# A change to a kernel

A Trainium2 kernel in raw Bass. Each change is traced through the code before it is run; then its result is given, and at the end why.

## The inputs

The reference program's inputs, by name, type and shape:

~~~text
L0_attn_x: float32 [8, 2048, 512]
L0_attn_Wq: float32 [512, 512]
L0_attn_Wk: float32 [512, 512]
L0_attn_Wv: float32 [512, 512]
L0_attn_Wo: float32 [512, 512]
L0_attn_Wg: float32 [512, 512]
L0_attn_Wb: float32 [512, 16]
L0_attn_cq_w: float32 [512, 4]
L0_attn_cq_b: float32 [512]
L0_attn_ck_w: float32 [512, 4]
L0_attn_ck_b: float32 [512]
L0_attn_cv_w: float32 [512, 4]
L0_attn_cv_b: float32 [512]
L0_attn_nw: float32 [32]
L0_ffn_weight: float32 [512, 512]
L0_ffn_bias: float32 [512]
~~~

## The kernel

This version passes the check below. Parts that the changes do not touch are left out, as marked.

~~~python
from contextlib import ExitStack
import concourse.bass as bass
from concourse import mybir
F32 = mybir.dt.float32
U32 = mybir.dt.uint32
ALU = mybir.AluOpType
ACT = mybir.ActivationFunctionType
AX_X = mybir.AxisListType.X
P = 128
D = 512
C = 32
H4 = P // C
Q4 = D // P
G = 256
NC = G // C
NT = G // P
TAPS = 4
BATCH = 8
# ... lines 19 to 27 left out
    def __init__(self, sem, per, first_group=0):
        self.sem, self.per = sem, per
        self.credit = (SLACK + first_group) * per
    def after(self, group, n):
        k, c = group
        return k * (2 * self.per) + ((c + SLACK) * self.per + n)
def back(group, n):
    return (group[0], group[1] - n)
def parity(group):
    return group[1] % 2
def index(group):
    return group[0] * 2 + group[1]
def build(nc, x, Wq, Wk, Wv, Wo, Wg, Wb, cq_w, cq_b, ck_w, ck_b, cv_w, cv_b, nw, Wf, bias, out):
    groups = x.shape[0] * x.shape[1] // G
    with ExitStack() as ctx:
        def sb(name, shape, dt=F32):
            return ctx.enter_context(nc.sbuf_tensor(name, [P] + shape, dt))
        signals = []
        def signal(name, per, first_group=0):
            s = Signal(ctx.enter_context(nc.semaphore(name)), per, first_group)
            signals.append(s)
            return s
        def sem(name):
            return ctx.enter_context(nc.semaphore(name))
# ... lines 52 to 54 left out
        w_b = sb("w_b", [Q4, P])
# ... lines 56 to 63 left out
        x_in = sb("x_in", [NT, D])
# ... lines 65 to 68 left out
        beta = sb("beta", [Q4, NC])
        raw = [sb(f"raw{p}", [2, TAPS - 1 + G]) for p in range(2)]
        acc = [sb(f"acc{p}", [2, G]) for p in range(2)]
        hist = sb("hist", [BATCH, 3, Q4, TAPS - 1])
        kq = [sb(f"kq{p}", [2, Q4, G]) for p in range(2)]
# ... lines 74 to 80 left out
        neg_b = [sb(f"neg_b{p}", [Q4, NC]) for p in range(2)]
# ... lines 82 to 84 left out
        p_t = [sb(f"p_t{p}", [Q4, NC, C]) for p in range(2)]
        k_tok = [sb(f"k_tok{p}", [Q4, NC, C]) for p in range(2)]
        v_tok = sb("v_tok", [Q4, NC, C])
        a_v = [sb(f"a_v{p}", [Q4, NC, C]) for p in range(2)]
        inv = sb("inv", [C, C])
        outer = sb("outer", [16 * 16])
        inv_t = sb("inv_t", [Q4 * NC, C])
        state_all = sb("state_all", [BATCH, Q4, C])
        state = [sb(f"state{p}", [Q4, C]) for p in range(2)]
# ... lines 94 to 96 left out
        gate = [sb(f"gate{p}", [Q4, G]) for p in range(2)]
        o_tok = [sb(f"o_tok{p}", [NC, Q4, C]) for p in range(2)]
# ... lines 99 to 103 left out
        x_res = sb("x_res", [NT, D])
        y_sb = sb("y_sb", [NT, D])
        x_1 = [sb(f"x_1{p}", [NT, D]) for p in range(2)]
        z_q = sb("z_q", [NT, D])
# ... lines 108 to 114 left out
        f_sb = sb("f_sb", [NT, D])
        norms = ["ln1", "lny", "ln2", "lnf"]
        bn = {n: sb("bn_" + n, [NT, 6]) for n in norms}
        mv = {n: sb("mv_" + n, [NT, 2]) for n in norms}
        ve = {n: sb("ve_" + n, [NT]) for n in norms}
        rstd = {n: sb("rstd_" + n, [NT]) for n in norms}
        shift = {n: sb("shift_" + n, [NT]) for n in norms}
        bank = [ctx.enter_context(nc.psum_tensor(f"bank{b}", [P, D], F32)) for b in range(BANKS)]
        chain_ps = ctx.enter_context(nc.psum_tensor("chain_ps", [P, D], F32))
        o_ps = [ctx.enter_context(nc.psum_tensor(f"o_ps{p}", [P, D], F32)) for p in range(2)]
# ... lines 125 to 133 stand in the diff
        gram_full = signal("gram_full", 4)
        gate_full = signal("gate_full", 2)
        z_full = signal("z_full", NC, -1)
        u_full = signal("u_full", NC, -1)
        s_full = signal("s_full", NC, -1)
        o_full = signal("o_full", NC, -1)
# ... lines 140 to 151 left out
        y_made = signal("y_made", 2, -2)
# ... lines 153 to 155 left out
        scales_made = signal("scales_made", 8)
        gram_made = signal("gram_made", 8)
        ktok_made = signal("ktok_made", 1)
        vtok_made = signal("vtok_made", 1)
# ... lines 160 to 167 stand in the diff
        o_stat = signal("o_stat", 3, -2)
        quant_made = signal("quant_made", 10, -3)
        f_made = signal("f_made", 2, -3)
        kscale_made = signal("kscale_made", 3)
# ... lines 172 to 174 left out
        x1_made = signal("x1_made", 2, -2)
        out_made = signal("out_made", 2, -3)
        held = sem("held")
        weights_in = sem("weights_in")
        init_pool = sem("init_pool")
        init_dve = sem("init_dve")
        wq_chain = sem("wq_chain")
# ... lines 182 to 194 stand in the diff
        emptied = {"beta": (tanh_made, 0, 1)}
        for n in range(2):
            emptied[f"x{n}"] = (xt_made, 0, n + 1)
            emptied[f"d{n}"] = (dt_made, 3, n + 1)
            emptied[f"f{n}"] = (f_made, 3, n + 1)
            emptied[f"y{n}"] = (y_made, 2, n + 1)
# ... lines 201 to 205 left out
        stage_of = {"x": "front", "b": "front", "k": "front", "q": "front", "v": "front",
                    "d": "last", "f": "last", "y": "tail", "g": "front"}
        def stage(name):
            return "front" if name.startswith("gram") else stage_of[name[0]]
        def bank_before(name, body, stages_by_body):
            n = order.index(name)
# ... lines 212 to 218 left out
        ALL = ("front", "back", "tail", "last")
        END = [("back", "tail", "last"), ("tail", "last"), ("last",)]
# ... lines 221 to 231 left out
        def rows(view, group):
            g = index(group)
            n = g % BATCH * steps_t + g // BATCH
            return view[n] if isinstance(n, int) else view[bass.ds(n, 1)].rearrange("o p s d -> (o p) s d")
        def slot(group):
            g = index(group) + BATCH
            n = g % BATCH
            return bass.ds(n, 1)
# ... lines 240 to 243 left out
        def _(sp):
# ... lines 245 to 247 left out
            sp.dma_start(x_in[:], rows(x_g, (0, 0))).then_inc(x_loaded.sem, 16)
            for name, w in zip("qkvg", (Wq, Wk, Wv, Wg)):
# ... lines 250 to 258 left out
            sp.dma_start(bias_row[:], bias.rearrange("(o n) -> o n", o=1).broadcast_to([P, D])).then_inc(weights_in, 16)
# ... lines 260 to 263 left out
            def load_next(i):
                sp.wait_ge(normed["ln1"].sem, normed["ln1"].after(i, 2))
                sp.dma_start(x_in[:], rows(x_g, (i[0], i[1] + 1))).then_inc(x_loaded.sem, 16)
            def load_residual(g):
                sp.wait_ge(x1_made.sem, x1_made.after(back(g, 1), 2))
                sp.dma_start(x_res[:], rows(x_g, g)).then_inc(res_loaded.sem, 16)
            def store(g):
                sp.wait_ge(out_made.sem, out_made.after(g, 2))
                sp.dma_start(rows(out_g, g), f_sb[:]).then_inc(stored.sem, 16)
# ... lines 273 to 291 left out
        def _(pe):
# ... lines 293 to 308 left out
            def turn_x(g, n, body, by_body):
                b = open_bank(f"x{n}", body, by_body)
                pe.wait_ge(normed["ln1"].sem, normed["ln1"].after(g, n + 1))
# ... lines 312 to 314 left out
            def project_beta(g, body, by_body):
                b = open_bank("beta", body, by_body)
                pe.wait_ge(xt_made.sem, xt_made.after(g, 2))
                for kc in range(Q4):
                    last = pe.matmul(b[:, 0:G], w_b[:, kc], x_t[:, kc], start=(kc == 0), stop=(kc == Q4 - 1))
# ... lines 320 to 332 left out
            def gram(q, g, body, by_body):
# ... lines 334 to 336 left out
                for c in range(NC):
                    for h in range(H4):
                        r = slice(C * h, C * h + C)
                        last = pe.matmul(b[r, c], kq[parity(g)][r, 0, q, C * c:C * c + C],
                                         kq[parity(g)][r, :, q, C * c:C * c + C], start=True, stop=True)
                last.then_inc(gram_full.sem, 1)
            def tiles(dst, lhs, rhs_of, first=None, stop=True):
                for q in range(Q4):
                    for h in range(H4):
                        r = slice(C * h, C * h + C)
                        start = True if first is None else (first and q == 0)
                        last = pe.matmul(dst[r, C * q:C * q + C], lhs(r, q), rhs_of(r, q), start=start, stop=stop,
                                         skip_group_check=first is not None)
                return last
# ... lines 351 to 356 stand in the diff
                key, st = kq[parity(g)], state[c % 2]
                tiles(chain_ps, lambda r, q: key[r, 0, q, C * c:C * c + C], lambda r, q: st[r, q]).then_inc(z_full.sem, 1)
                pe.wait_ge(o_made.sem, o_made.after(g, c - 1))
                pe.sem_inc(held, 1)
                tiles(o_ps[c % 2], lambda r, q: key[r, 1, q, C * c:C * c + C], lambda r, q: st[r, q], first=True, stop=False)
            def solve(g, c):
# ... lines 363 to 366 left out
                tiles(chain_ps, lambda r, q: inv_t[r, q * NC + c], lambda r, q: rhs[r, q]).then_inc(u_full.sem, 1)
            def update(g, c):
                pe.wait_ge(u_made.sem, u_made.after(g, c + 1))
                pe.sem_inc(held, 1)
                p = parity(g)
                tiles(chain_ps, lambda r, q: k_tok[p][r, q, c], lambda r, q: u_sb[r, q]).then_inc(s_full.sem, 1)
                tiles(o_ps[c % 2], lambda r, q: p_t[p][r, q, c], lambda r, q: u_sb[r, q], first=False).then_inc(o_full.sem, 1)
# ... lines 374 to 397 left out
            def body(i, stages, by_body):
                g0, g1, g2, g3 = (back(i, n) for n in range(4))
                for c in range(NC):
                    for n, step in enumerate((read_state, solve, update)):
                        if "back" in stages:
                            step(g1, c)
                        for item in plan[3 * c + n].split():
# ... lines 405 to 408 left out
                            if name == "beta":
# ... lines 410 to 414 left out
                            elif name[0] == "d":
                                turn_d(g3, int(name[1]), i, by_body)
                            elif name[0] == "f":
                                linear(g3, int(name[1]), kcs, i, by_body)
                            elif name[0] == "y":
                                project_out(g2, int(name[1]), kcs, i, by_body)
# ... lines 421 to 425 left out
        def _(act):
# ... lines 427 to 440 left out
            def beta_half_tanh(g):
                act.wait_ge(beta_full.sem, beta_full.after(g, 1))
                act.wait_ge(scales_made.sem, scales_made.after(back(g, 1), 1))
                act.activation(beta_tanh[:], bank[bank_no["beta"]][:, 0:G], ACT.Tanh, scale=0.5).then_inc(tanh_made.sem, 1)
# ... lines 445 to 449 left out
            def first_tap(g, item):
                t, half = item // 2, item % 2
                name = "kqv"[t] + str(half)
                b = bank[bank_no[name]][:].rearrange("p (m t) -> p m t", m=2)
                act.wait_ge(proj_full.sem, proj_full.after(g, item + 1))
                act.wait_ge(conv_made.sem, conv_made.after(g, 6 * (item - 1)))
                act.activation(raw[item % 2][:, :, TAPS - 1:TAPS - 1 + G], b, ACT.Copy).then_inc(raw_made.sem, 1)
                act.wait_ge(silu_made.sem, silu_made.after(g, item - 1))
                for m in range(2):
                    ch = 2 * half + m
                    act.activation(acc[item % 2][:, m], b[:, m], ACT.Identity, scale=conv_w[:, t, ch, TAPS - 1:TAPS],
                                   bias=conv_b[:, t, ch:ch + 1]).then_inc(tap_made.sem, 1)
            def silu(g, item):
                t, half = item // 2, item % 2
                act.wait_ge(conv_made.sem, conv_made.after(g, 6 * (item + 1)))
                if item == 0:
                    act.wait_ge(o_full.sem, o_full.after(back(g, 2), NC))
                if item == 4:
                    act.wait_ge(vtok_made.sem, vtok_made.after(back(g, 1), 1))
                dst = v_ch[:, 2 * half:2 * half + 2] if t == 2 else kq[parity(g)][:, t, 2 * half:2 * half + 2]
                act.activation(dst, acc[item % 2][:], ACT.Silu).then_inc(silu_made.sem, 1)
            def square_of(g, t):
                act.wait_ge(silu_made.sem, silu_made.after(g, 2 * t + 2))
                if t == 0:
                    act.wait_ge(o_stat.sem, o_stat.after(back(g, 2), 1))
                else:
                    act.wait_ge(scales_made.sem, scales_made.after(g, 3))
                act.activation(square[:].rearrange("p q c t -> p q (c t)"), kq[parity(g)][:, t], ACT.Square).then_inc(square_made.sem, 1)
            def gate_silu(g, half):
                act.wait_ge(gated.sem, gated.after(back(g, 2), 1))
                act.wait_ge(gate_full.sem, gate_full.after(g, half + 1))
                act.activation(gate[parity(g)][:, 2 * half:2 * half + 2],
                               bank[bank_no[f"g{half}"]][:].rearrange("p (m t) -> p m t", m=2), ACT.Silu).then_inc(gate_made.sem, 1)
            def move_o(g, c):
                if c == 0:
                    act.wait_ge(o_norm.sem, o_norm.after(back(g, 2), 2))
                act.wait_ge(o_full.sem, o_full.after(g, c + 1))
                act.activation(o_tok[parity(g)][:, c], o_ps[c % 2][:, 0:P].rearrange("p (q v) -> p q v", q=Q4), ACT.Copy).then_inc(o_made.sem, 1)
            def square_o(g):
                act.wait_ge(o_made.sem, o_made.after(g, NC))
                act.wait_ge(scales_made.sem, scales_made.after(last_front(back(g, -1)), 7))
                act.activation(square[:].rearrange("p a b v -> p (a b v)"),
                               o_tok[parity(g)][:].rearrange("p c q v -> p (c q v)"), ACT.Square).then_inc(osq_made.sem, 1)
            def move_y(g, n):
                act.wait_ge(x1_made.sem, x1_made.after(back(g, 1), n + 1))
                act.wait_ge(y_full.sem, y_full.after(g, n + 1))
                act.activation(y_sb[:, n], bank[bank_no[f"y{n}"]][:], ACT.Copy).then_inc(y_made.sem, 1)
            def norm_rows(name, g, dst, src):
                act.wait_ge(rstd_made[name].sem, rstd_made[name].after(g, 4))
                for n in range(NT):
                    act.activation(dst[:, n], src[:, n], ACT.Identity, scale=rstd[name][:, n:n + 1],
                                   bias=shift[name][:, n:n + 1]).then_inc(normed[name].sem, 1)
            def norm_x(g):
                act.wait_ge(xt_full.sem, xt_full.after(back(g, 1), 2))
                norm_rows("ln1", g, x_n, x_in)
            def norm_x1(g):
                act.wait_ge(quant_made.sem, quant_made.after(back(g, 1), 10))
                norm_rows("ln2", g, z_q, x_1[parity(g)])
            norm_x((0, 0))
            def body(i, stages, by_body):
                g0, g1, g2, g3 = (back(i, n) for n in range(4))
                front, rec, tail, end = (s in stages for s in ALL)
                if front:
                    move_x(g0, 0)
# ... lines 514 to 526 stand in the diff
                if front:
                    first_tap(g0, 2)
                    silu(g0, 1)
# ... lines 530 to 569 stand in the diff
                    norm_rows("lnf", g3, f_sb, f_sb)
                if rec:
                    move_o(g1, 7)
# ... lines 573 to 580 stand in the diff
            dve.drain().then_inc(init_dve, 1)
            dve.wait_ge(init_dve, 1)
            dve.wait_ge(weights_in, 16 * n_weight_dmas)
            wb_in = x_t[:].rearrange("p a b -> p (a b)")[:, 0:Q4 * 16].rearrange("p (c q h) -> p c h q", c=Q4, q=Q4)
            wb_out = w_b[:].rearrange("p c (h r) -> p c h r", h=H4)
# ... lines 586 to 591 stand in the diff
                blocks = "p s (b e) -> p (s b) e"
                flat = "p s b -> p (s b)"
                t, st = z_q[:].rearrange("p s n -> p (s n)"), step_q[:].rearrange("p s n -> p (s n)")
                steps = (
                    lambda: dve.tensor_reduce(amax[:].rearrange(flat), src[:].rearrange(blocks, e=C), AX_X, ALU.max,
                                              apply_absolute_value=True),
                    lambda: dve.tensor_scalar(scale_q[:], amax[:], 1.0 / FP6_MAX, EPS_MX, ALU.mult, ALU.max),
                    lambda: dve.reciprocal(inv_scale[:], scale_q[:]),
                    lambda: dve.tensor_tensor(z_q[:].rearrange(blocks, e=C), src[:].rearrange(blocks, e=C),
                                              per_block(inv_scale[:].rearrange(flat)), ALU.mult),
                    lambda: dve.tensor_scalar(st.bitcast(U32), t.bitcast(U32), 0x7F800000, None, ALU.bitwise_and),
                    lambda: dve.tensor_scalar(st, st, 1.0, None, ALU.max),
                    lambda: dve.scalar_tensor_tensor(t, st, -2.0 ** -23, t, ALU.mult, ALU.add),
                    lambda: dve.scalar_tensor_tensor(t, st, ROUND, t, ALU.mult, ALU.add),
                    lambda: dve.scalar_tensor_tensor(t, st, -ROUND, t, ALU.mult, ALU.add),
                    lambda: dve.tensor_tensor(x_d[:].rearrange(blocks, e=C), z_q[:].rearrange(blocks, e=C),
                                              per_block(scale_q[:].rearrange(flat)), ALU.mult),
# ... lines 609 to 616 left out
            dve.drain().then_inc(prepared, 1)
            def norm_stats(name, g, n, src, ready):
                s = norm_made[name]
                dve.wait_ge(*ready)
# ... lines 621 to 631 stand in the diff
                ms = slice(2 * half, 2 * half + 2)
                kept = hist[:, slot(g), t, ms]
# ... lines 634 to 639 stand in the diff
                dve.wait_ge(tap_made.sem, tap_made.after(g, 2 * item + 2))
                for j in range(TAPS - 1):
                    for m in range(2):
                        if j:
# ... lines 644 to 649 stand in the diff
                dve.transpose(beta_tok[:].rearrange("p c q -> p (c q)"), beta_tanh[:]).then_inc(s.sem, 1)
                dve.wait_ge(s.sem, s.after(g, 1))
                dve.wait_ge(kscale_made.sem, kscale_made.after(back(g, 1), 2))
                dve.tensor_scalar(beta[:].rearrange("p q c -> p c q"), beta_tok[:, :, 0:Q4], 0.5, 0.5,
                                  ALU.mult, ALU.add).then_inc(s.sem, 1)
            def key_scales(g):
                s = scales_made
                dve.wait_ge(square_made.sem, square_made.after(g, 1))
                dve.tensor_reduce(ssk[:].rearrange("p q c -> p (q c)"), square[:].rearrange("p q c t -> p (q c) t"), AX_X,
                                  ALU.add, apply_transpose=True).then_inc(s.sem, 1)
                dve.wait_ge(s.sem, s.after(g, 3))
                dve.tensor_scalar(ssk_eps[:], ssk[:], EPS_L2, None, ALU.add).then_inc(s.sem, 1)
# ... lines 662 to 664 left out
                dve.scalar_tensor_tensor(neg_b[parity(g)][:], beta[:], -1.0, rk2[:], ALU.mult, ALU.mult).then_inc(s.sem, 1)
            def query_term(g):
                s = scales_made
                dve.wait_ge(square_made.sem, square_made.after(g, 2))
                dve.tensor_reduce(ssq[:].rearrange("p q c -> p (q c)"), square[:].rearrange("p q c t -> p (q c) t"), AX_X,
                                  ALU.add, apply_transpose=True).then_inc(s.sem, 1)
                dve.wait_ge(s.sem, s.after(g, 7))
                dve.tensor_scalar(q_term[parity(g)][:].rearrange("p c q -> p q c"), ssq[:], EPS_RMS * C,
                                  EPS_RMS * C * EPS_L2, ALU.mult, ALU.add).then_inc(s.sem, 1)
            def take_gram(g, q):
# ... lines 675 to 677 left out
                dve.wait_ge(inv_begun.sem, inv_begun.after(back(g, 1), 1))
                dve.tensor_tensor(neg_b_gram[:, NC * q:NC * q + NC], b[:, :, 0], per_block(neg_b[parity(g)][:, q]),
                                  ALU.mult).then_inc(gram_made.sem, 1)
                dve.wait_ge(o_full.sem, o_full.after(back(g, 2), NC))
                dve.tensor_tensor(p_t[parity(g)][:, q], b[:, :, 1], mask_incl[:, None, :].broadcast_to([P, NC, C]),
                                  ALU.mult).then_inc(gram_made.sem, 1)
            def turn_keys(g):
                dve.wait_ge(silu_made.sem, silu_made.after(g, 2))
                dve.wait_ge(s_full.sem, s_full.after(back(g, 2), NC))
                dve.transpose(k_tok[parity(g)][:].rearrange("p q c t -> p (q c t)"),
                              kq[parity(g)][:, 0].rearrange("p q t -> p (q t)")).then_inc(ktok_made.sem, 1)
# ... lines 689 to 692 left out
                dve.transpose(v_tok[:].rearrange("p q c t -> p (q c t)"),
                              v_ch[:].rearrange("p q t -> p (q t)")).then_inc(vtok_made.sem, 1)
            def begin_inverse(g):
                dve.wait_ge(gram_masked.sem, gram_masked.after(g, Q4))
# ... lines 697 to 724 stand in the diff
                dve.wait_ge(s.sem, s.after(g, 2 * c))
                dve.tensor_tensor(z_scaled[:], chain_ps[:, 0:P].rearrange("p (q v) -> p q v", q=Q4), per_block(neg_b[p][:, :, c]),
                                  ALU.mult).then_inc(s.sem, 1)
                if c == 0:
# ... lines 729 to 731 left out
                dve.tensor_tensor(rhs[:], a_v[p][:, :, c], z_scaled[:], ALU.add).then_inc(s.sem, 1)
            def make_u(g, c):
                dve.wait_ge(u_full.sem, u_full.after(g, c + 1))
                dve.tensor_tensor(u_sb[:], chain_ps[:, 0:P].rearrange("p (q v) -> p q v", q=Q4), rhs[:], ALU.add)\
                   .then_inc(u_made.sem, 1)
            def make_state(g, c):
                if c == 0:
                    dve.wait_ge(state_got.sem, state_got.after(g, 1))
# ... lines 740 to 746 stand in the diff
                dve.wait_ge(osq_made.sem, osq_made.after(g, 1))
                dve.tensor_reduce(o_mean[:].rearrange("p c q -> p (c q)"), square[:].rearrange("p a b v -> p (a b) v"),
                                  AX_X, ALU.add).then_inc(s.sem, 1)
                dve.wait_ge(s.sem, s.after(g, 1))
                dve.wait_ge(o_norm.sem, o_norm.after(back(g, 1), 1))
                dve.scalar_tensor_tensor(o_var[:], o_mean[:], 1.0 / C, q_term[parity(g)][:], ALU.mult, ALU.add)\
                   .then_inc(s.sem, 1)
            def turn_o(g):
                s = o_stat
                dve.wait_ge(o_norm.sem, o_norm.after(g, 2))
# ... lines 757 to 766 stand in the diff
                for n in part:
                    if n == 4:
                        dve.wait_ge(gated.sem, gated.after(g, 1))
                    if n == 0:
                        dve.wait_ge(normed["ln2"].sem, normed["ln2"].after(g, 2))
                    else:
                        dve.wait_ge(s.sem, s.after(g, n))
                    if n == 9:
                        dve.wait_ge(dt_full.sem, dt_full.after(back(g, 1), 2))
                    steps[n]().then_inc(s.sem, 1)
            def add_bias(g, n):
# ... lines 778 to 840 stand in the diff
        @block.gpsimd
        def _(pool):
            for t, value in ((ident, 0.0), (mask_incl, 1.0), (minus_half, -0.5)):
                pool.memset(t[:], value).then_inc(init_pool, 1)
# ... lines 845 to 848 left out
            for mask, base, sign in ((mask_incl, 0, 1), (mask_rows, -1, -1)):
                for h in range(H4):
                    r = slice(C * h, C * h + C)
                    pool.wait_ge(init_pool, 5 + h + (H4 if mask is mask_rows else 0))
# ... lines 853 to 856 left out
            def make_rstd(name, g):
                s = rstd_made[name]
                pool.wait_ge(norm_made[name].sem, norm_made[name].after(g, 4))
                pool.sem_inc(held, 1)
                pool.tensor_scalar(ve[name][:], mv[name][:, :, 1], EPS_LN, None, ALU.add).then_inc(s.sem, 1)
                pool.wait_ge(s.sem, s.after(g, 1))
                pool.wait_ge(normed[name].sem, normed[name].after(back(g, 1), 2))
                pool.tensor_tensor(rstd[name][:], ve[name][:], minus_half[:, 0:NT], ALU.pow).then_inc(s.sem, 1)
                pool.wait_ge(s.sem, s.after(g, 2))
                pool.tensor_tensor(shift[name][:], mv[name][:, :, 0], rstd[name][:], ALU.mult).then_inc(s.sem, 1)
                pool.wait_ge(s.sem, s.after(g, 3))
                pool.sem_inc(held, 1)
                pool.tensor_scalar(shift[name][:], shift[name][:], -1.0, None, ALU.mult).then_inc(s.sem, 1)
            def key_norms(g):
# ... lines 871 to 875 left out
                pool.tensor_tensor(a_scale[:], beta[:], rk[:], ALU.mult).then_inc(s.sem, 1)
            def blocks_times(dst, src, scale):
                return pool.tensor_tensor(dst.rearrange("p a b e -> p (a b) e"), src.rearrange("p a b e -> p (a b) e"),
                                          scale.rearrange("p a b -> p (a b)")[:, :, None].broadcast_to([P, Q4 * NC, C]), ALU.mult)
            def scale_values(g):
# ... lines 881 to 884 left out
                blocks_times(a_v[parity(g)][:], v_tok[:], a_scale[:]).then_inc(s.sem, 1)
            def mask_gram(g, q):
                pool.wait_ge(gram_made.sem, gram_made.after(g, 2 * q + 1))
                m = neg_b_gram[:, NC * q:NC * q + NC]
                pool.tensor_tensor(m, m, mask_rows[:, None, :].broadcast_to([P, NC, C]), ALU.mult).then_inc(gram_masked.sem, 1)
            def scale_o(g):
# ... lines 891 to 897 left out
                blocks_times(o_scaled, o_tok[parity(g)][:], o_rstd[:]).then_inc(s.sem, 1)
            def gate_o(g):
# ... lines 900 to 902 left out
                pool.tensor_tensor(o_gated[:], o_ch.rearrange("p q c t -> p q (c t)"), gate[parity(g)][:], ALU.mult)\
                    .then_inc(gated.sem, 1)
            def add_residual(g):
                pool.wait_ge(res_loaded.sem, res_loaded.after(g, 16))
                pool.wait_ge(out_made.sem, out_made.after(back(g, 2), 2))
                for n in range(NT):
                    pool.wait_ge(normed["lny"].sem, normed["lny"].after(g, n + 1))
                    pool.tensor_tensor(x_1[parity(g)][:, n], y_sb[:, n], x_res[:, n], ALU.add).then_inc(x1_made.sem, 1)
            def add_x1(g):
                for n in range(NT):
                    pool.wait_ge(normed["lnf"].sem, normed["lnf"].after(g, n + 1))
                    pool.tensor_tensor(f_sb[:, n], f_sb[:, n], x_1[parity(g)][:, n], ALU.add).then_inc(out_made.sem, 1)
            make_rstd("ln1", (0, 0))
# ... lines 916 to 938 stand in the diff
            bodies(pool, body)
_INS = ['L0_attn_x', 'L0_attn_Wq', 'L0_attn_Wk', 'L0_attn_Wv', 'L0_attn_Wo', 'L0_attn_Wg', 'L0_attn_Wb', 'L0_attn_cq_w',
        'L0_attn_cq_b', 'L0_attn_ck_w', 'L0_attn_ck_b', 'L0_attn_cv_w', 'L0_attn_cv_b', 'L0_attn_nw', 'L0_ffn_weight',
        'L0_ffn_bias']
def kernel(**inputs):
    import numpy as _np
    import concourse.bacc as _bacc
    from concourse import mybir as _mybir
    from concourse.bass_utils import run_bass_kernel_spmd as _run
# ... lines 948 to 958 left out
~~~

## The check

Each version is built for the chip and then run in the instruction-level simulator with its race detector on. The run must end, and the outputs must be finite and agree with the reference within bounds. A version can fail by a data race, a semaphore race, a deadlock, NaN or inf, wrong values, a read of memory that it has not written, or a refusal by the build. The simulator fills memory that was never written with NaN and refuses most reads of bytes that still belong to an earlier tile.

## Change 1, to the kernel above

~~~diff
--- before.py
+++ after.py
@@ -125,9 +125,9 @@
         x_loaded = signal("x_loaded", 16)
         res_loaded = signal("res_loaded", 16)
         stored = signal("stored", 16)
-        norm_made = {n: signal("norm_" + n, 4, f) for n, f in zip(norms, (0, -2, -2, -3))}
-        rstd_made = {n: signal("rstd_" + n, 4, f) for n, f in zip(norms, (0, -2, -2, -3))}
-        normed = {n: signal("normed_" + n, 2, f) for n, f in zip(norms, (0, -2, -2, -3))}
+        norm_made = {n: signal("norm_" + n, 4, f) for n, f in zip(norms, (0, -2, -3, -3))}
+        rstd_made = {n: signal("rstd_" + n, 4, f) for n, f in zip(norms, (0, -2, -3, -3))}
+        normed = {n: signal("normed_" + n, 2, f) for n, f in zip(norms, (0, -2, -3, -3))}
         xt_full = signal("xt_full", 2)
         beta_full = signal("beta_full", 1)
         proj_full = signal("proj_full", 6)
@@ -160,8 +160,7 @@
         inv_begun = signal("inv_begun", 1)
         inv_step = signal("inv_step", 2 * (C - 2))
         invt_made = signal("invt_made", 1)
-        state_got = signal("state_got", 1, -1)
-        state_put = signal("state_put", 1, -1)
+        state_got = signal("state_got", 1)
         rhs_made = signal("rhs_made", 2 * NC, -1)
         u_made = signal("u_made", NC, -1)
         state_made = signal("state_made", NC, -1)
@@ -182,13 +181,13 @@
         wt_full = sem("wt_full")
         wt_moved = sem("wt_moved")
         prepared = sem("prepared")
-        plan = ("x0 x1", "k0.0", "k0.1 beta",
-                "k1.0 k1.1", "q0.0", "q0.1 q1.0",
-                "q1.1", "d0 d1 v0.0", "gram0",
-                "gram1", "gram2", "gram3",
-                "v0.1", "y0.0 y0.1", "y1.0",
-                "y1.1 v1.0", "v1.1", "f0.0 f0.1",
-                "f1.0", "f1.1", "g0.0 g0.1",
+        plan = ("x0 x1", "k0.0", "k0.1",
+                "k1.0 k1.1", "q0.0 beta", "q0.1 q1.0",
+                "q1.1 v0.0", "v0.1", "gram0 v1.0",
+                "gram1 v1.1", "gram2 y0.0", "gram3 y0.1",
+                "y1.0", "y1.1", "d0 d1",
+                "f0.0", "f0.1", "f1.0",
+                "f1.1", "g0.0", "g0.1",
                 "g1.0", "g1.1", "")
         order = list(dict.fromkeys(item.split(".")[0] for slot_items in plan for item in slot_items.split()))
         bank_no = {name: n % BANKS for n, name in enumerate(order)}
@@ -351,6 +350,7 @@
             def read_state(g, c):
                 if c == 0:
                     pe.wait_ge(state_got.sem, state_got.after(g, 1))
+                    pe.wait_ge(state_made.sem, state_made.after(back(g, 1), NC))
                 else:
                     pe.wait_ge(state_made.sem, state_made.after(g, c))
                 pe.sem_inc(held, 1)
@@ -514,13 +514,15 @@
                     move_x(g0, 1)
                 if tail:
                     square_o(g2)
+                if end:
+                    norm_x1(g3)
                 if front:
                     first_tap(g0, 0)
-                    beta_half_tanh(g0)
                 if rec:
                     move_o(g1, 0)
                 if front:
                     first_tap(g0, 1)
+                    beta_half_tanh(g0)
                     silu(g0, 0)
                 if rec:
                     move_o(g1, 1)
@@ -530,40 +532,37 @@
                     square_of(g0, 0)
                     first_tap(g0, 3)
                     silu(g0, 2)
+                    first_tap(g0, 4)
+                if rec:
+                    move_o(g1, 2)
+                if front:
+                    silu(g0, 3)
+                    square_of(g0, 1)
+                    first_tap(g0, 5)
+                    silu(g0, 4)
+                if rec:
+                    move_o(g1, 3)
+                if tail:
+                    move_y(g2, 0)
+                if front:
+                    norm_x(back(g0, -1))
+                if tail:
+                    move_y(g2, 1)
+                if rec:
+                    move_o(g1, 4)
                 if end:
                     move_d(g3, 0)
                     move_d(g3, 1)
+                if front:
+                    silu(g0, 5)
                 if rec:
-                    move_o(g1, 2)
-                if front:
-                    silu(g0, 3)
-                    square_of(g0, 1)
-                if rec:
-                    move_o(g1, 3)
-                if front:
-                    first_tap(g0, 4)
-                if tail:
-                    move_y(g2, 0)
-                if rec:
-                    move_o(g1, 4)
-                if tail:
-                    move_y(g2, 1)
-                if front:
-                    first_tap(g0, 5)
-                    silu(g0, 4)
-                    norm_x(back(g0, -1))
+                    move_o(g1, 5)
                 if tail:
                     norm_rows("lny", g2, y_sb, y_sb)
-                if rec:
-                    move_o(g1, 5)
-                if front:
-                    silu(g0, 5)
+                if front:
+                    gate_silu(g0, 0)
                 if rec:
                     move_o(g1, 6)
-                if front:
-                    gate_silu(g0, 0)
-                if tail:
-                    norm_x1(g2)
                 if front:
                     gate_silu(g0, 1)
                 if end:
@@ -573,8 +572,8 @@
             bodies(act, body)
         @block.vector
         def _(dve):
-            for t in (inv_t, k_tok[1], p_t[1], kq[1], a_v[1], neg_b[1], state_all, hist, o_tok[0], o_tok[1], gate[0], gate[1],
-                      x_res, x_1[0], x_1[1], z_q, w_b):
+            for t in (inv_t, k_tok[1], p_t[1], kq[1], a_v[1], neg_b[1], state_all, state[0], hist, o_tok[0], o_tok[1], gate[0], gate[1],
+                      x_res, x_1[0], x_1[1], w_b):
                 dve.memset(t[:], 0.0)
             dve.memset(q_term[0][:], 1.0)
             dve.memset(q_term[1][:], 1.0)
@@ -586,6 +585,10 @@
             for kc in range(Q4):
                 dve.tensor_copy(wb_out[:, kc, :, 0:Q4], wb_in[:, kc])
             dve.tensor_scalar(w_o[:], w_o[:], nw_col[:], None, ALU.mult)
+            def weave(*parts):
+                parts = list(parts)
+                while parts:
+                    parts = [p for p in parts if next(p, parts) is not parts]
             def per_block(view):
                 return view[:, :, None].broadcast_to([P, view.shape[1], C])
             def quantise(src):
@@ -621,11 +624,12 @@
                 if n == 0:
                     dve.wait_ge(rstd_made[name].sem, rstd_made[name].after(back(g, 1), 4))
                 dve.bn_stats(bn[name][:, n], src[:, n]).then_inc(s.sem, 1)
+                yield
                 dve.wait_ge(s.sem, s.after(g, 2 * n + 1))
                 dve.sem_inc(held, 1)
                 dve.bn_aggr(mv[name][:, n], bn[name][:, n]).then_inc(s.sem, 1)
             def norm_x_stats(g, n):
-                norm_stats("ln1", g, n, x_in, (x_loaded.sem, x_loaded.after(g, 16)))
+                return norm_stats("ln1", g, n, x_in, (x_loaded.sem, x_loaded.after(g, 16)))
             def convolve(g, item):
                 t, half = item // 2, item % 2
                 r, a = raw[item % 2], acc[item % 2]
@@ -634,6 +638,7 @@
                 kept = kept.rearrange("p o m j -> p (o m) j")
                 dve.wait_ge(conv_made.sem, conv_made.after(g, 6 * (item - 1)))
                 dve.tensor_scalar(r[:, :, 0:TAPS - 1], kept, 1.0, None, ALU.mult).then_inc(hist_moved.sem, 1)
+                yield
                 dve.wait_ge(raw_made.sem, raw_made.after(g, item + 1))
                 dve.wait_ge(hist_moved.sem, hist_moved.after(g, 2 * item + 1))
                 dve.tensor_scalar(kept, r[:, :, G:G + TAPS - 1], 1.0, None, ALU.mult).then_inc(hist_moved.sem, 1)
@@ -644,6 +649,7 @@
                             dve.wait_ge(conv_made.sem, conv_made.after(g, 6 * item + 2 * (j - 1) + m + 1))
                         dve.scalar_tensor_tensor(a[:, m], r[:, m, j:j + G], conv_w[:, t, 2 * half + m, j:j + 1], a[:, m],
                                                  ALU.mult, ALU.add).then_inc(conv_made.sem, 1)
+                        yield
             def make_beta(g):
                 s = scales_made
                 dve.wait_ge(tanh_made.sem, tanh_made.after(g, 1))
@@ -697,28 +703,31 @@
                 dve.wait_ge(invt_made.sem, invt_made.after(back(g, 1), 1))
                 dve.transpose(inv[:].rearrange("p i j -> p j i"),
                               neg_b_gram[:].rearrange("p u j -> p j u")).then_inc(inv_begun.sem, 1)
-            def eliminate(g, j):
-                n = C - 1 - j
+            def eliminate(g, js):
                 s = inv_step
-                o = outer[:, 0:n * j].rearrange("p (i c) -> p i c", c=j)
-                if j == 1:
-                    dve.wait_ge(inv_begun.sem, inv_begun.after(g, 1))
-                else:
-                    dve.wait_ge(s.sem, s.after(g, 2 * j - 2))
-                dve.tensor_tensor(o, inv[:, j + 1:, j:j + 1].broadcast_to([P, n, j]),
-                                  inv[:, j:j + 1, 0:j].broadcast_to([P, n, j]), ALU.mult).then_inc(s.sem, 1)
-                dve.wait_ge(s.sem, s.after(g, 2 * j - 1))
-                dve.tensor_tensor(inv[:, j + 1:, 0:j], inv[:, j + 1:, 0:j], o, ALU.add).then_inc(s.sem, 1)
+                for j in js:
+                    n = C - 1 - j
+                    o = outer[:, 0:n * j].rearrange("p (i c) -> p i c", c=j)
+                    if j == 1:
+                        dve.wait_ge(inv_begun.sem, inv_begun.after(g, 1))
+                    else:
+                        dve.wait_ge(s.sem, s.after(g, 2 * j - 2))
+                    dve.tensor_tensor(o, inv[:, j + 1:, j:j + 1].broadcast_to([P, n, j]),
+                                      inv[:, j:j + 1, 0:j].broadcast_to([P, n, j]), ALU.mult).then_inc(s.sem, 1)
+                    yield
+                    dve.wait_ge(s.sem, s.after(g, 2 * j - 1))
+                    dve.tensor_tensor(inv[:, j + 1:, 0:j], inv[:, j + 1:, 0:j], o, ALU.add).then_inc(s.sem, 1)
+                    yield
             def turn_inverse(g):
                 dve.wait_ge(inv_step.sem, inv_step.after(g, 2 * (C - 2)))
                 dve.wait_ge(u_full.sem, u_full.after(back(g, 1), NC))
                 dve.transpose(inv_t[:].rearrange("p u i -> p i u"), inv[:]).then_inc(invt_made.sem, 1)
+            def kept_state(g):
+                return state_all[:, slot(g)].rearrange("p o q v -> p (o q) v")
             def get_state(g):
-                dve.wait_ge(state_put.sem, state_put.after(back(g, 1), 1))
-                dve.tensor_scalar(state[0][:], state_all[:, slot(g)].rearrange("p o q v -> p (o q) v"), 1.0, None, ALU.mult).then_inc(state_got.sem, 1)
-            def put_state(g):
-                dve.wait_ge(state_made.sem, state_made.after(g, NC))
-                dve.tensor_scalar(state_all[:, slot(g)].rearrange("p o q v -> p (o q) v"), state[0][:], 1.0, None, ALU.mult).then_inc(state_put.sem, 1)
+                dve.wait_ge(state_made.sem, state_made.after(back(g, 1), NC - 1))
+                dve.wait_ge(o_full.sem, o_full.after(back(g, 1), NC - 1))
+                dve.tensor_scalar(state[0][:], kept_state(g), 1.0, None, ALU.mult).then_inc(state_got.sem, 1)
             def make_rhs(g, c):
                 p, s = parity(g), rhs_made
                 dve.wait_ge(z_full.sem, z_full.after(g, c + 1))
@@ -740,7 +749,8 @@
                 else:
                     dve.wait_ge(state_made.sem, state_made.after(g, c))
                 dve.wait_ge(s_full.sem, s_full.after(g, c + 1))
-                dve.tensor_tensor(state[(c + 1) % 2][:], chain_ps[:, 0:P].rearrange("p (q v) -> p q v", q=Q4), state[c % 2][:],
+                new = state[(c + 1) % 2][:] if c < NC - 1 else kept_state(g)
+                dve.tensor_tensor(new, chain_ps[:, 0:P].rearrange("p (q v) -> p q v", q=Q4), state[c % 2][:],
                                   ALU.add).then_inc(state_made.sem, 1)
             def o_variance(g):
                 s = o_stat
@@ -757,10 +767,10 @@
                 dve.wait_ge(quant_made.sem, quant_made.after(back(g, 1), 9))
                 dve.transpose(o_ch.rearrange("p q c t -> p c q t"), o_scaled).then_inc(s.sem, 1)
             def norm_y_stats(g, n):
-                norm_stats("lny", g, n, y_sb, (y_made.sem, y_made.after(g, n + 1)))
+                return norm_stats("lny", g, n, y_sb, (y_made.sem, y_made.after(g, n + 1)))
             def norm_x1_stats(g):
                 for n in range(NT):
-                    norm_stats("ln2", g, n, x_1[parity(g)], (x1_made.sem, x1_made.after(g, n + 1)))
+                    yield from norm_stats("ln2", g, n, x_1[parity(g)], (x1_made.sem, x1_made.after(g, n + 1)))
             def quantise_part(g, part):
                 s = quant_made
                 steps = quantise(z_q)
@@ -778,63 +788,66 @@
                 dve.wait_ge(stored.sem, stored.after(back(g, 1), 16))
                 dve.wait_ge(f_full.sem, f_full.after(g, n + 1))
                 dve.tensor_tensor(f_sb[:, n], bank[bank_no[f"f{n}"]][:], bias_row[:], ALU.add).then_inc(f_made.sem, 1)
-                norm_stats("lnf", g, n, f_sb, (f_made.sem, f_made.after(g, n + 1)))
+                yield from norm_stats("lnf", g, n, f_sb, (f_made.sem, f_made.after(g, n + 1)))
             for n in range(NT):
-                norm_x_stats((0, 0), n)
+                weave(norm_x_stats((0, 0), n))
             def body(i, stages, by_body):
                 g0, g1, g2, g3 = (back(i, n) for n in range(4))
                 front, rec, tail, end = (s in stages for s in ALL)
-                def front_part(n):
-                    if n in (3, 5, 6, 8, 14, 17):
-                        convolve(g0, (3, 5, 6, 8, 14, 17).index(n))
-                    if n == 4:
-                        make_beta(g0)
-                    if n in (7, 12):
-                        norm_x_stats(back(g0, -1), (n - 7) // 5)
+                def front_part(n, *beside):
+                    if n in (3, 7):
+                        beside += (norm_x_stats(back(g0, -1), (n - 3) // 4),)
+                    if n in (4, 5, 6, 8, 10, 14):
+                        beside += (convolve(g0, (4, 5, 6, 8, 10, 14).index(n)),)
                     if n == 9:
                         key_scales(g0)
                     if 9 <= n < 13:
                         take_gram(g0, n - 9)
-                    if n == 10:
+                    if n == 13:
+                        begin_inverse(g0)
+                    if n >= 13:
+                        js = (1, 5, 7, 11, 14, 16, 18, 21, 24, 27, C - 1, C - 1)[n - 13:n - 11]
+                        beside += (eliminate(g0, range(*js)),)
+                    weave(*beside)
+                    if n == 4:
+                        make_beta(g0)
+                    if n == 11:
                         turn_keys(g0)
                     if n == 12:
                         query_term(g0)
-                    if n == 13:
-                        begin_inverse(g0)
-                    if n == 19:
+                    if n == 17:
                         turn_values(g0)
-                    eliminated = (1, 4, 8, 10, 13, 15, 17, 19, 21, 24, 28, C - 1)
-                    if n > 12:
-                        for j in range(eliminated[n - 13], eliminated[n - 12]):
-                            eliminate(g0, j)
+                    if n == 22:
+                        get_state(g0)
                 def tail_part(n):
-                    if n == 4:
+                    if n == 1:
                         o_variance(g2)
-                    if n == 7:
+                    if n == 8:
                         turn_o(g2)
-                    if n in (15, 17):
-                        norm_y_stats(g2, (n - 15) // 2)
-                    if n == 20:
-                        norm_x1_stats(g2)
+                    if n in (15, 16):
+                        return (norm_y_stats(g2, n - 15),)
+                    return ()
                 def last_part(n):
-                    if n in (0, 1, 2, 4):
-                        quantise_part(g3, {0: range(0, 4), 1: range(4, 7), 2: range(7, 9), 4: range(9, 10)}[n])
+                    if n == 0:
+                        return (norm_x1_stats(g3),)
+                    if n in (2, 3, 6, 7):
+                        quantise_part(g3, {2: range(0, 4), 3: range(4, 7), 6: range(7, 8), 7: range(8, 10)}[n])
                     if n in (18, 21):
-                        add_bias(g3, (n - 18) // 3)
-                if rec:
-                    get_state(g1)
+                        return (add_bias(g3, (n - 18) // 3),)
+                    return ()
                 for c in range(NC):
                     for n, step in enumerate((make_rhs, make_u, make_state)):
                         if rec:
                             step(g1, c)
+                        beside = ()
                         if end:
-                            last_part(3 * c + n)
+                            beside += last_part(3 * c + n)
                         if tail:
-                            tail_part(3 * c + n)
+                            beside += tail_part(3 * c + n)
                         if front:
-                            front_part(3 * c + n)
-                if rec:
-                    put_state(g1)
+                            front_part(3 * c + n, *beside)
+                        else:
+                            weave(*beside)
                 if front:
                     turn_inverse(g0)
             bodies(dve, body)
@@ -916,23 +929,25 @@
             def body(i, stages, by_body):
                 g0, g1, g2, g3 = (back(i, n) for n in range(4))
                 front, rec, tail, end = (s in stages for s in ALL)
+                if end:
+                    make_rstd("ln2", g3)
                 if tail:
                     scale_o(g2)
+                if front:
+                    make_rstd("ln1", back(g0, -1))
+                if tail:
                     gate_o(g2)
                 if front:
                     mask_gram(g0, 0)
                     mask_gram(g0, 1)
                     mask_gram(g0, 2)
                     mask_gram(g0, 3)
-                    make_rstd("ln1", back(g0, -1))
                     key_norms(g0)
                 if tail:
                     make_rstd("lny", g2)
                     add_residual(g2)
                 if front:
                     scale_values(g0)
-                if tail:
-                    make_rstd("ln2", g2)
                 if end:
                     make_rstd("lnf", g3)
                     add_x1(g3)
~~~

### Trace

1. Hunks in order. ln2 signals (`norm_made`, `rstd_made`, `normed`): first group -2 becomes -3. `state_got`: first group -1 becomes 0; `state_put` goes. `plan`: new order, so new bank numbers. PE `read_state`: one more wait at c=0. ACT body: `norm_x1` takes g3 near the top; tanh, taps, moves and `norm_x` move. DVE: memset of `z_q` dropped, `state[0]` added; `weave` and generators; `get_state` moves into the front; `put_state` goes and `make_state` c=7 writes `state_all`; new slot tables. Pool: ln2 takes g3 and comes first, ln1 moves before `gate_o`.

2. Credits. `after((0,c),n)` is (c+SLACK)*per+n and the credit is (SLACK+first)*per. For ln2 the first body has g3=(0,-3) and the credit is (SLACK-3)*4. `rstd_made.after(-4,4)` equals exactly that, so `norm_stats` starts. `x1_made.after(-3,2)` = (SLACK-3)*2+2 = (SLACK-2)*2, its credit. `state_got.after(-1,1)` = SLACK, its credit. The new `state_made.after(-2,8)` = (SLACK-1)*8, its credit. Every first-trip wait is met, and group -3 increments ln2 as lnf's first group does.

3. First-body data. `x_1[1]` (parity of -3) is zeroed. Is `z_q` read unwritten now? `quantise_part(g3, range(0,4))` waits `normed["ln2"].after(g,2)`, after ACT `norm_x1(g3)` wrote both rows. Group -1 reads `state[0]`, newly zeroed, where `get_state(g1)` used to fill it. `state[1]` is written by `make_state` c=0 before PE reads it at c=1.

4. Does PE reach `state[0]` and `kq[1]` before the DVE memsets complete? In the first body the `state_got` wait now falls to credit alone, so the order must come from the setup: DVE ends with `dve.drain().then_inc(prepared, 1)`. PE also needs `w_b` and the scaled `w_o`, both DVE-made in that setup. PE's own wait before the body is in lines left out; this remains the weak point of the evidence.

5. State handover. `make_state` writes `state[(c+1)%2]`: c=0 to [1], c=1 to [0], c=6 to [1], c=7 to `kept_state(g)`. `get_state(g0)` at n=22 overwrites `state[0]`. Its last readers are `make_state(g1,6)` at n=20, covered by `state_made.after(back(g,1), NC - 1)`, and PE `read_state(g1,6)`, covered by `o_full` reaching 7, incremented by `update(g1,6)` later in PE order; the Trainium skill's TensorE page says matmuls complete in program order. c=7 reads only `state[1]`. Safe.

6. Slots. `get_state(g0)` reads slot g0%8, last written by group g0-8, seven bodies back, behind the same `state_made` count. `make_state(g1,7)` writes slot (g0-1)%8, a different one. Its own slot was read by `get_state(g1)`, whose completion `make_state` c=0 waits on. Group -1 gives (-1+8)%8=7 and writes zero. The last body with a front loads the last group's state, so the END bodies need no `get_state`.

7. `chain_ps` across groups: `read_state(g,0)` overwrites what `make_state(g-1,7)` reads. The removed put/get chain used to order that; the new `pe.wait_ge(state_made.sem, state_made.after(back(g, 1), NC))` does it now. It also orders `state[1]`: `make_state(g,0)` waits `s_full(g,1)`, which follows that PE wait.

8. `weave`: `next(p, parts)` gives the list itself at exhaustion, so a finished part drops and a yielded None stays. Are all generators driven? `norm_x_stats`, `norm_y_stats`, `norm_x1_stats`, `add_bias`, `convolve` and `eliminate` all reach `weave`, including the preloop call and the branch without front; `yield from` carries the inner ones. `quantise_part` has no yield and is called directly.

9. `eliminate` slices: n=13 gives (1,5), n=14 (5,7), n=17 (14,16), n=22 (27,31), n=23 (31,31), empty. So j=1..30 give 60 increments = 2*(C-2). Each half waits on the one before; `outer` is reused only after the add, through `2 * j - 2`.

10. Banks. Three named PSUM tensors beside `bank` leave five of the eight; BANKS itself is in a left-out line. With five: x0 0, x1 1, k0 2, k1 3, q0 4, beta 0, q1 1, v0 2, gram0 3, v1 4, gram1 0, gram2 1, y0 2, gram3 3, y1 4, d0 0, d1 1, f0 2, f1 3, g0 4, g1 0. Accumulations split over slots never have another name opening the same bank between: q0.0, beta, q0.1 use 4, 0, 4; v1.0, gram1, v1.1 use 4, 0, 4; y0.0, gram3, y0.1 use 2, 3, 2. The predecessors (beta after x0, gram3 after gram0, y1 after v1, f0 after y0) are all emptied earlier in the schedule. `bank_before`'s details are left out, but it works from `order`.

11. Deadlock, early slots. DVE n=0: `make_rhs` needs PE's first step, then ln2 stats need the previous body's x1. Pool `make_rstd("ln2")` follows; ACT reaches `norm_x1` after `move_x` (PE plan[0]) and `square_o`. DVE n=1 `o_variance` needs `square_o`, ahead of `norm_x1` on ACT; no loop. n=2 quantise needs `norm_x1`. n=4 `make_beta` needs tanh, after `first_tap(1)` (k1, plan[3]) and beta (plan[4]); PE issues plan[4] after `solve(1)`, fed by DVE n=3. Closed.

12. Middle slots. `convolve` items 0..5 fall at n=4,5,6,8,10,14. `first_tap(4)` needs v0 (plan[7]) and `conv_made` 18 (n=6). Even if gram0 at plan[8] needs all four key/query silus, DVE n=8 needs `update(2)`, issued before plan[8]'s items, and `turn_o`'s waits, then runs `convolve(3)`. `square_of(1)` needs `scales_made` 3 at n=9. Pool: ln1 at n=7, then `gate_o` after `turn_o` n=8, then y0 at plan[10]. `turn_o` waits `quant_made` 9 of g3, issued at n=7. `scale_o`'s own waits are left out.

13. Late slots. PE step 15 needs `move_o(3)`, after `silu(4)` (n=10). Step 18 needs `move_o(4)`, after `move_y(1)` (y1.1, plan[13]) and `norm_x`. Step 21 needs `move_o(5)`, after `move_d` (plan[14]) and `silu(5)` (n=14). `turn_values` n=17 needs that same `silu(5)`. Bias at n=18 and 21 follows f0 (plan[16]) and f1 (plan[18]). All point backward.

14. `x_1` parity: in one body `add_residual(g2)` writes one buffer while `norm_x1(g3)`, the stats and `add_x1(g3)` read the other. Its wait `out_made(back(g,2),2)` comes after g4's output, which descends from `norm_x1(g4)`. `z_q` is rewritten only after `quant_made` 10 of g4. Ordered.

15. Operands: `tensor_tensor` into `kept_state` is SBUF with the view that `put_state` wrote, one PSUM input and one SBUF input; the Trainium skill's PSUM page allows one PSUM tensor input.

16. No printed line breaks. The riskiest new access is the `get_state` write of `state[0]` before the group's last chunk, closed by its `state_made` and `o_full` waits. Residual risks are PE's first-body order behind `prepared` and `scale_o`'s unseen waits. The forecast is a pass.

Verdict before the run: it passes the check (chance of passing: 77 in 100).

### Result

The version passed the check.

## Why change 1 passed

A near version failed with a data race:

~~~text
PsumBankConflict: PSUM bank conflict (core 0): PE WRITE(chain_ps) and the earlier DVE READ(chain_ps) both use PSUM bank 5, partitions 0-31, and nothing orders them: the earlier instruction is DVE instruction #240 and engine PE is only synchronized with DVE instructions through #239.
Prior Instruction I-4644 : DVE TensorTensor out=[dt.float32@state_all_set:R[DVE_tmp_4651][[1024, 128], [1, 128]]] in=[dt.float32@chain_ps_set:[[512, 128], [1, 128]], dt.float32@state1_set:[[128, 128], [1, 128]]] op=AluOpType.add  update:S[state_made]++1
[cut]
~~~

From that version to this one (the hunks that bear on the fault; 10 others are left out):

~~~diff
--- before.py
+++ after.py
@@ -351,4 +351,5 @@
                 if c == 0:
                     pe.wait_ge(state_got.sem, state_got.after(g, 1))
+                    pe.wait_ge(state_made.sem, state_made.after(back(g, 1), NC))
                 else:
                     pe.wait_ge(state_made.sem, state_made.after(g, c))
~~~

The weakest place is `chain_ps` at the group boundary. `make_state(g, 7)` on DVE reads it and now writes `kept_state(g)`; PE's `read_state(g+1, 0)` then overwrites it.

Before the change, `put_state` waited for `state_made` at `NC`, `get_state` waited for `state_put`, and PE waited for `state_got`, so PE followed that last read. Now `get_state(g0)` is issued at n=22, before `make_state(g1, 7)` at n=23, and waits only for `NC - 1`. `state_got` can therefore be met while the last chunk is unread. The added `pe.wait_ge(state_made.sem, state_made.after(back(g, 1), NC))` restores the order.

The near version lacks that wait. Its message names the pair: a DVE add reading `chain_ps` and `state1`, writing `state_all`, updating `state_made`, as #240, with PE synchronized only through #239. Those operands fit only chunk 7. That #239 is `get_state` is likely, as it stands just before; its id is not printed.

The deciding rule is the Trainium skill's PSUM page and the message together: different engines on one bank and quadrant need an order. The 10 other differing hunks are left out here; none of them is needed to explain the message.

The trace in hindsight. The forecast was right. Step 7 decided it: it named `chain_ps`, the lost put/get order and the PE wait that replaces it, the very pair in the near version's message. Step 16 ranked the `state[0]` write as riskier, but step 7 had already closed the real place.



Step 4 rested on the left-out PE wait before the body, step 10 on the left-out BANKS value and `bank_before`, and step 12 on `scale_o`'s left-out waits. The message's bank 5 for `chain_ps` agrees with five banks before it. The pass settles those doubts for the simulator's run only; the chip was not run.

To carry over. When a state load is moved ahead of the previous group's last update, list every order that the old store/load semaphore chain gave besides the state itself, such as PE's reuse of the PSUM bank which that update still reads, and find the wait that now gives each one.
